# A change to a kernel

A Trainium2 kernel in raw Bass. Each change is traced through the code before it is run; then its result is given, and at the end why.

## The inputs

From the reference program:

~~~python
kernel_name = 'mk_gnn_resnorm_d4_gnn_r16_63c99c'
~~~

The reference program's inputs, by name, type and shape:

~~~text
x: float32 [6250, 64]
src: int32 [200000]
dst: int32 [200000]
edge_weight: float32 [200000]
edge_weight1: float32 [200000, 1]
L0_gnn_W: float32 [64, 128]
L0_gnn_b: float32 [64]
L2_gnn_W1: float32 [129, 64]
L2_gnn_b1: float32 [64]
L2_gnn_W2: float32 [64, 64]
L2_gnn_b2: float32 [64]
L3_gnn_W1_l: float32 [64, 128]
L3_gnn_b1: float32 [128]
L3_gnn_W1_r: float32 [64, 128]
L3_gnn_W2_l: float32 [128, 64]
L3_gnn_b2: float32 [64]
L3_gnn_W2_r: float32 [128, 64]
~~~

## The kernel

This version passes the check below. Parts that the changes do not touch are left out, as marked.

~~~python
from contextlib import ExitStack
import concourse.bass as bass
from concourse import mybir
F32 = mybir.dt.float32
BF16 = mybir.dt.bfloat16
F16 = mybir.dt.float16
I32 = mybir.dt.int32
ALU = mybir.AluOpType
ACT = mybir.ActivationFunctionType
AX = mybir.AxisListType
P = 128
Q = 125
D = 64
HID = 128
STEPS = 34
GNODES = 5
SLOTS = 256
EPS = 1e-5
PASSES = 6
L0, L1A, L1B, L2, L3A, L3B = range(PASSES)
def build_program(nc, x, src, dst, edge_w, edge_e, L0_W, L0_b, L2_W1, L2_b1, L2_W2, L2_b2,
                  L3_W1_l, L3_b1, L3_W1_r, L3_W2_l, L3_b2, L3_W2_r, out):
    N_NODES = x.shape[0]
    N_EDGES = src.shape[0]
    EPP = -(-N_EDGES // (P * 2 * STEPS)) * 2 * STEPS
    EDGES = P * EPP
    TAIL = N_EDGES - (P - 1) * EPP
    CHUNKS = EPP // STEPS
    PAIRS = CHUNKS // 2
    NPP = N_NODES // Q
    GT = 5
    GROUPS = NPP // GT
    BPP = 4
    BLK = EPP // BPP
    BLOCKS = P * BPP
    NO_NODE = 8191.0
    PART_ONE = 10
    RING = 11
    ZROWS = 23
    ZSTORES = EPP // ZROWS
    HALVES = SLOTS // P
    NGROUPS = N_NODES // GNODES
    GBLK = NGROUPS // Q
    COLS = NPP * GNODES
    BATCH = 5
    BT = BATCH * HALVES
    GPB = Q // GNODES
    ITG = 2 * GPB
    ITB = ITG // BATCH
    TURNS = NGROUPS // ITG
    BANK = 512
    BUILD_BANKS = 5
    FAR = 10000.0
    AROW = NPP * Q
    assert 0 < TAIL <= EPP and NPP * Q == N_NODES and GT * GROUPS == NPP and BPP * BLK == EPP
    assert ZSTORES * ZROWS == EPP and RING * BLK <= 2 * STEPS * D and GT * D <= BANK and N_NODES < NO_NODE
    assert NGROUPS * GNODES == N_NODES and GBLK * Q == NGROUPS and TURNS * ITG == NGROUPS
    assert GROUPS % 2 == 0 and COLS <= 256 and ITG % BUILD_BANKS == 0 and ITB % 2 == 0 and ZSTORES == 2 * (TURNS + GROUPS - 1)
    COUNTS, WEIGHTS = "counts", "weights"
    MATRIX = {L0: COUNTS, L1A: WEIGHTS, L1B: WEIGHTS, L3A: COUNTS, L3B: COUNTS}
    def dram(name, shape, dt=F32):
        return nc.dram_tensor(name, shape, dt, kind="Internal").ap()
    running = dram("running", (EDGES, D))
    running_w = dram("running_w", (EDGES, 1))
    first_rows = dram("first_rows", (EDGES + N_NODES, D))
    dst_blocks = dram("dst_blocks", (BLOCKS, BLK))
# ... lines 67 to 71 left out
    def tiles_of(table, g):
        return table.rearrange("(j q) d -> q j d", q=Q)[:, g * GT:(g + 1) * GT, :]
    with ExitStack() as ctx:
        def sb(name, shape, dt=F32):
            return ctx.enter_context(nc.sbuf_tensor(name, shape, dt))
        def sem(name):
            return ctx.enter_context(nc.semaphore(name))
        stream = sb("stream", [P, 3 * AROW])
        node_room = sb("node_room", [P, 3 * NPP * D])
        SETF = BT * P * 4 // 2 + BT * COLS // 2
        operand_room = sb("operand_room", [P, 2 * SETF])
        def in_room(room, at, n, dt=F32):
            words = n if dt in (F32, I32) else n // 2
            piece = room[:, at:at + words]
            return piece if dt == F32 else piece.bitcast(dt)
# ... lines 87 to 90 left out
        A_SLOT = {WEIGHTS: [0, 1, 2, 0, 1], COUNTS: [0, 1, 2, 3, 4]}
        CH = STEPS * D
# ... lines 93 to 98 left out
        tab1 = in_room(node_room, NPP * D, NPP * D).rearrange("p (j d) -> p j d", d=D)
        keep = in_room(node_room, 2 * NPP * D, NPP * D).rearrange("p (j d) -> p j d", d=D)
        tab0 = ends
        NT = NGROUPS * HALVES
        key_t = in_room(node_room, 0, NT)
        lo_t = in_room(node_room, NT, NT, BF16)
        wp_t = [in_room(node_room, NT + (i + 1) * NT // 2, NT, BF16) for i in range(3)]
        e_tmp = [in_room(node_room, i * EPP, EPP) for i in range(6)]
        onehot = [[in_room(operand_room, b * SETF + i * BT * P // 2, BT * P, BF16)
                   .rearrange("p (c t) -> p c t", t=BT) for i in range(4)] for b in range(2)]
        high = [in_room(operand_room, b * SETF + 2 * BT * P, BT * COLS, BF16)
                .rearrange("p (t c) -> p t c", c=COLS) for b in range(2)]
        group_rows = [in_room(operand_room, i * SLOTS, SLOTS) for i in range(6)]
        PART = NPP // 2
        DVE_SPLITS = (1, 3, 5, 7)
        SHARE = NPP - 10
        PWORDS = PART * 3 * D // 2
        parts = {k: [in_room(room, at, PART * 3 * D, BF16).rearrange("p (j c) -> p j c", c=3 * D)
                     for room, at in places]
                 for k, places in ((L0, ((operand_room, 0), (operand_room, PWORDS))),
                                   (L3A, ((operand_room, 0), (operand_room, PWORDS))),
                                   (L3B, ((operand_room, 2 * PWORDS), (node_room, 0))))}
        rest_l3 = in_room(node_room, PWORDS, GT * D).rearrange("p (j d) -> p j d", d=D)
        src_all = sb("src_all", [P, EPP], I32)
        same_all = sb("same_all", [P, EPP])
        w_all = sb("w_all", [P, EPP])
        idx_c = [sb(f"idx_c{s}", [P, STEPS], I32) for s in range(2)]
        same_c = [sb(f"same_c{s}", [P, STEPS]) for s in range(2)]
        w_c = [sb(f"w_c{s}", [P, STEPS]) for s in range(2)]
        state = sb("state", [P, D])
        dstate = sb("dstate", [P, D])
        xcur = sb("xcur", [P, NPP, D])
# ... lines 131 to 135 left out
        node_f, blk_f, cnt, upto, below, deg, has, dinv, norm, norm_has, tmpn, wend, wcarry = (
            sb(n, [P, NPP]) for n in ("node_f", "blk_f", "cnt", "upto", "below", "deg", "has", "dinv", "norm",
                                      "norm_has", "tmpn", "wend", "wcarry"))
# ... lines 139 to 153 left out
        low_iota = sb("low_iota", [P, P * BT], BF16).rearrange("p (c t) -> p c t", t=BT)
# ... lines 155 to 175 left out
        ps = ctx.enter_context(nc.psum_tensor("ps", [P, 8 * BANK], F32))
        def bank(b, n=1):
            return ps[:, b * BANK:(b + n) * BANK]
# ... lines 179 to 183 left out
        SUM_BANK = [0, 1, 2, 0, 1]
# ... lines 185 to 210 left out
        wdeg_rdy = sem("wdeg_rdy")
        norm_root = sem("norm_root")
# ... lines 213 to 221 left out
        group_ps = sem("group_ps")
# ... lines 223 to 225 left out
        pool_rdy = sem("pool_rdy")
# ... lines 227 to 259 left out
        tab_rdy = sem("tab_rdy")
# ... lines 261 to 268 left out
        WITH_CAT = (L0, L1B, L2, L3A)
        WITH_HID = (L3A,)
        WITH_LN = (L0, L1B, L2, L3B)
        TAB_DVE = (L0, L1A, L2, L3B)
        TAB_ACT = (L1B, L3A)
        GATHER = {"linear": (L2,), "gather": (L0, L1A, L1B, L2, L3A, L3B)}
        LINEAR = {m: tuple(k for k in range(PASSES) if k not in GATHER[m]) for m in GATHER}
        TO_DRAM = {m: tuple(k - 1 for k in GATHER[m] if k > 0) for m in GATHER}
        def count(users, k, g):
            return users.index(k) * GROUPS + g + 1
        def before(users, k):
            return sum(u < k for u in users)
        def steps3(tile):
            return tile.rearrange("p (t d) -> p t d", d=D)
        def frow3(s):
            return steps3(frow[:, s * CH:(s + 1) * CH])
        def ps3(p, w, n=GT):
            return p[0:Q, 0:n * w].rearrange("p (j d) -> p j d", d=w)
        def per_node(col, g, w=D):
            return col[0:Q, g * GT:(g + 1) * GT].unsqueeze(2).to_broadcast([Q, GT, w])
        def row_bc(i, n=GT):
            return rows[0:Q, i:i + 1, :].to_broadcast([Q, n, D])
        def grp(tile, g):
            return tile[0:Q, g * GT:(g + 1) * GT, :]
        def tab_out_of(k, mode):
            return tab0 if k == L1A and mode == "linear" else tab1
        def tab_in_of(k):
            return {L1A: tab1, L1B: tab0}[k]
        def split(eng, k, table, rest, lo, hi):
            half = parts[k][lo // PART]
            piece = [half[0:Q, lo % PART:lo % PART + hi - lo, i * D:(i + 1) * D] for i in range(3)]
            eng.tensor_copy(piece[0], table)
            eng.drain()
            eng.tensor_tensor(rest, table, piece[0], ALU.subtract)
            eng.drain()
            eng.tensor_copy(piece[1], rest)
            eng.drain()
            eng.tensor_tensor(rest, rest, piece[1], ALU.subtract)
            eng.drain()
            eng.tensor_copy(piece[2], rest)
            eng.drain()
            eng.sem_inc(parts_rdy, 1)
        def both(eng, run):
            eng.wait_ge(flag_rdy, 1)
            fits = eng.value_load(flag_i[0:1, 0:1], min_val=0, max_val=1)
            with eng.If(fits):
                run("linear")
            with eng.Else():
                run("gather")
            eng.drain()
        @block.sync
        def _(sp):
            def load_edges(tile, flat, signal):
                main = flat[0:(P - 1) * EPP].rearrange("(p t) -> p t", p=P - 1)
                sp.dma_start(tile[0:P - 1, :], main).then_inc(signal, 16)
                last = flat[(P - 1) * EPP:N_EDGES].rearrange("(p t) -> p t", p=1)
                sp.dma_start(tile[P - 1:P, 0:TAIL], last).then_inc(signal, 16)
# ... lines 326 to 329 left out
            load_edges(src_all, src, src_in)
            sp.dma_start(xcur[0:Q, :, :], x.rearrange("(j q) d -> q j d", q=Q)).then_inc(x_in, 16)
            sp.wait_ge(dst_float, 1)
            sp.dma_start(dst_blocks.rearrange("(p b) t -> p (b t)", p=P), dst_all[:, :]).then_inc(dblk_out, 16)
# ... lines 334 to 349 left out
            for tile, at in ((gstart, 0), (gend, GNODES)):
                groups = edges_upto[at:at + N_NODES].rearrange("(b q r) -> q b r", q=Q, r=GNODES)
                sp.dma_start(tile[0:Q, :], groups[:, :, 0], allow_slow_non_contiguous=True).then_inc(below_in, 16)
            flat_first = first_rows[0:EDGES, :].rearrange("(p t) d -> p (t d)", p=P)
            def zero_first(n):
                sp.dma_start(flat_first[:, bass.ds(n * (ZROWS * D), ZROWS * D)], zeros[:, :]).then_inc(zero_out, 16)
            def store_matrices():
                with sp.Fori(0, TURNS) as i:
                    for b in range(2):
                        sp.wait_ge(evac, i * ITG + (BUILD_BANKS + (b + 1) * GPB))
                        for what in (WEIGHTS, COUNTS):
                            to = a_dram[what].rearrange("j p c -> p j c")[:, bass.ds(i * 2 + b, 1), :]
                            sp.dma_start(to, stage[what][b][:, :].unsqueeze(1)).then_inc(stage_out[b], 16)
                        zero_first(i * 2 + b)
                    for b in range(2):
                        sp.wait_ge(stage_out[b], (i + 1) * 32)
                        sp.sem_inc(stage_free, 1)
# ... lines 367 to 387 left out
            def store(k, s, pair):
                rows_of = running.rearrange("(p t) d -> p (t d)", p=P)
                sp.wait_ge(summed[k], 2 * pair + s + 1)
                source = frow[:, s * CH:(s + 1) * CH] if k == L2 else msg[s][:, :]
                sp.dma_start(rows_of[:, bass.ds((2 * pair + s) * CH, CH)], source).then_inc(stored[k][s], 16)
            def load_first(s, pair):
                sp.dma_start(frow[:, s * CH:(s + 1) * CH],
                             flat_first[:, bass.ds((2 * pair + s) * CH, CH)]).then_inc(frow_in[s], 16)
            def store_nodes(k, g, mode):
                if k in TO_DRAM[mode]:
                    if k in TAB_DVE:
                        sp.wait_ge(tab_rdy, count(TAB_DVE, k, g))
                    else:
                        sp.wait_ge(prod_tab, count(TAB_ACT, k, g))
                    source = xcur if k == L2 else tab_out_of(k, mode)
                    sp.dma_start(tiles_of(tables[k + 1], g), grp(source, g)).then_inc(tab_out, 16)
                if k == L1B:
                    sp.wait_ge(drow_rdy, g + 1)
                    sp.dma_start(tiles_of(dst_table, g), grp(keep, g)).then_inc(drow_out, 16)
                if k == L3B:
                    sp.wait_ge(tab_rdy, count(TAB_DVE, k, g))
                    sp.dma_start(tiles_of(out, g), grp(xcur, g)).then_inc(out_done, 16)
            def run(mode):
                if mode == "linear":
                    store_matrices()
                else:
                    with sp.Fori(0, ZSTORES) as n:
                        zero_first(n)
                for k in range(PASSES):
                    if k in GATHER[mode]:
                        if k == L2:
                            load_edges(w_all, edge_e, e_in)
                            sp.wait_ge(scattered, 16 * NPP)
                            sp.wait_ge(b0_in, 16)
                            sp.dma_start(steps3(flat_first)[:, 0, :], b0row[:, :]).then_inc(b0_out, 16)
                            sp.wait_ge(b0_out, 16)
                            load_first(0, 0)
                            load_first(1, 0)
                        with sp.Fori(0, PAIRS - 1) as pair:
                            for s in range(2):
                                store(k, s, pair)
                                if k == L2:
                                    sp.wait_ge(stored[k][s], pair * 16 + 16)
                                    load_first(s, pair + 1)
                        for s in range(2):
                            store(k, s, PAIRS - 1)
                        for g in range(GROUPS):
                            store_nodes(k, g, mode)
                    else:
                        load_a(k, 0)
                        if k in (L1B, L3B):
                            for g in range(1, GROUPS):
                                load_a(k, g)
                                store_nodes(k, g - 1, mode)
                            store_nodes(k, GROUPS - 1, mode)
                        else:
                            with sp.Fori(1, GROUPS) as g:
                                load_a(k, g)
                                if k == L1A:
                                    for n in range(2):
                                        zero_first(g * 2 + (2 * TURNS - 2 + n))
                sp.wait_ge(out_done, 16 * GROUPS)
                sp.wait_ge(zero_out, 16 * ZSTORES)
            both(sp, run)
        @block.gpsimd
        def _(pool):
            def numbers(tile, pattern):
                return pool.iota(tile, pattern=pattern, base=0, channel_multiplier=0)
            pool.memset(dst_int[:, :], int(NO_NODE)).then_inc(filled, 1)
# ... lines 457 to 480 left out
            def gather_weights():
                pool.wait_ge(pack_out, 16 * 7)
                pool.wait_ge(end_rdy, 1)
                for j in range(NPP):
                    pool.indirect_dma_start(wend[0:Q, j:j + 1], None, running_w[:, :],
                                            bass.IndirectOffsetOnAxis(end_i[0:Q, j:j + 1], 0)).then_inc(wend_in, 16)
            def gather_groups():
                for b in range(GBLK):
                    if b >= 2:
                        pool.wait_ge(group_ps, b - 1)
                    for i in range(3):
                        pool.indirect_dma_start(group_rows[(b % 2) * 3 + i][0:Q, :], None, packed[i][:, :],
                                                bass.IndirectOffsetOnAxis(gstart_i[0:Q, b:b + 1], 0))\
                            .then_inc(group_in, 16)
                    pool.wait_ge(group_in, 48 * (b + 1))
            def build_part():
                with pool.Fori(0, TURNS) as i:
                    for bt in range(ITB):
                        pool.wait_ge(lo_rdy, i * ITB + (bt + 1))
                        pool.sem_inc(pool_go, 1)
                        wp = wp_t[2][:, bass.ds(i * (ITB * BT) + bt * BT, BT)]
                        pool.tensor_tensor(onehot[bt % 2][3], onehot[bt % 2][0],
                                           wp.unsqueeze(1).to_broadcast([P, P, BT]), ALU.mult).then_inc(pool_rdy, 1)
            def gather_chunk(k, s):
                for t in range(STEPS):
                    pool.indirect_dma_start(steps3(msg[s])[:, t, :], None, tables[k][:, :],
                                            bass.IndirectOffsetOnAxis(idx_c[s][:, t:t + 1], 0))\
                        .then_inc(gathered[k][s], 16)
            def run(mode):
                if mode == "linear":
                    gather_groups()
                    build_part()
                    pool.wait_ge(ops_rdy, TURNS * ITB)
                    pool.wait_ge(grp_done, 2 * BATCH + NGROUPS)
                    split(pool, L0, xcur[0:Q, SHARE:NPP, :], tab1[0:Q, SHARE:NPP, :], SHARE, NPP)
                gather_weights()
                for k in GATHER[mode]:
                    if k == L2:
                        pool.wait_ge(zero_out, 16 * ZSTORES)
                        for j in range(NPP):
                            if j % GT == 0:
                                pool.wait_ge(drow_rdy, j // GT + 1)
                            pool.indirect_dma_start(first_rows[:, :],
                                                    bass.IndirectOffsetOnAxis(start_i[0:Q, j:j + 1], 0),
                                                    keep[0:Q, j, :], None).then_inc(scattered, 16)
                        pool.wait_ge(drow_out, 16 * GROUPS)
                        pool.indirect_dma_start(b0row[:, :], None, dst_table[:, :],
                                                bass.IndirectOffsetOnAxis(first_i[:, 0:1], 0)).then_inc(b0_in, 16)
                    if k > 0:
                        pool.wait_ge(tab_out, 16 * GROUPS * (TO_DRAM[mode].index(k - 1) + 1))
                    for s in range(2):
                        pool.wait_ge(aux_rdy[k], s + 1)
                        gather_chunk(k, s)
                    if mode == "linear":
                        numbers(spill.bitcast(I32), [[Q, NPP], [1, Q]]).then_inc(spill_num, 1)
                    with pool.Fori(0, PAIRS - 1) as pair:
                        for s in range(2):
                            if k == L2:
                                pool.wait_ge(msg_used, pair * 2 + (s + 1))
                            else:
                                pool.wait_ge(stored[k][s], (pair + 1) * 16)
                            pool.wait_ge(aux_rdy[k], pair * 2 + (s + 3))
                            pool.sem_inc(pool_go, 1)
                            gather_chunk(k, s)
                    for s in range(2):
                        pool.wait_ge(stored[k][s], 16 * PAIRS)
                    if GATHER[mode].index(k):
                        pool.wait_ge(joined, GATHER[mode].index(k) * GROUPS)
                    for j in range(NPP):
                        pool.indirect_dma_start(ends[0:Q, j, :], None, running[:, :],
                                                bass.IndirectOffsetOnAxis(end_i[0:Q, j:j + 1], 0))\
                            .then_inc(ends_in[j // GT], 16)
                if mode == "linear":
                    for g in range(GROUPS):
                        if g in DVE_SPLITS:
                            continue
                        pool.wait_ge(tab_rdy, count(TAB_DVE, L2, g))
                        split(pool, L3A, grp(xcur, g), grp(tab1, g), g * GT, (g + 1) * GT)
                    for g in range(GROUPS):
                        pool.wait_ge(prod_tab, count(TAB_ACT, L3A, g))
                        split(pool, L3B, grp(tab1, g), rest_l3[0:Q], g * GT, (g + 1) * GT)
            both(pool, run)
        @block.scalar
        def _(act):
# ... lines 565 to 578 left out
            def copy_out():
                act.sem_inc(evac, BUILD_BANKS)
                act.sem_inc(stage_free, 2)
                with act.Fori(0, TURNS) as i:
                    for gi in range(ITG):
                        b, at = gi // GPB, (gi % GPB) * GNODES
                        if gi % GPB == 0:
                            act.wait_ge(stage_free, i * 2 + (b + 1))
                        act.wait_ge(grp_done, i * ITG + (2 * BATCH + gi + 1))
                        for what, col in ((COUNTS, 0), (WEIGHTS, 256)):
                            place = stage[what][b].rearrange("p (h q) -> p h q", q=Q)[:, :, at:at + GNODES]
                            psum = bank(gi % BUILD_BANKS)[:, col:col + COLS].rearrange("p (h r) -> p h r", r=GNODES)
                            ins = act.copy(place, psum)
                        ins.then_inc(evac, 1)
            def aux(k, s, pair):
                at = bass.ds((2 * pair + s) * STEPS, STEPS)
                if k in (L1A, L1B, L2):
                    act.copy(w_c[s][:, :], w_all[:, at])
                act.copy(same_c[s][:, :], same_all[:, at])
                act.copy(idx_c[s][:, :], src_all[:, at])
                act.drain()
                act.sem_inc(aux_rdy[k], 1)
            def root(k, g):
                act.wait_ge(var_rdy, count(WITH_LN, k, g))
                act.activation(std[0:Q, :], var[0:Q, :], ACT.Sqrt, bias=eps1[0:Q, :], scale=1.0 / D)\
                   .then_inc(std_rdy, 1)
            def nodes(k, g, mode):
# ... lines 606 to 617 left out
                    kr = D if k in (L1B, L2) else 2 * D
                    act.wait_ge(turned, count(WITH_CAT, k, g))
                    if (k, g) != (WITH_CAT[0], 0):
                        act.wait_ge(prod, count(WITH_CAT, k, g) - 1)
                    act.copy(catT[0:kr, :, 0:Q], ps_t[0:kr, 0:GT * P].rearrange("p (j c) -> p j c", c=P)[:, :, 0:Q])\
                       .then_inc(turned_sb, 1)
                if k in WITH_HID:
                    act.wait_ge(hid_ps, count(WITH_HID, k, g))
                    act.activation(hidT[:, :, 0:Q], ps_t[:, 0:GT * P].rearrange("p (j c) -> p j c", c=P)[:, :, 0:Q],
                                   ACT.Relu, bias=b3[:, :]).then_inc(hid_sb, 1)
                if k in TAB_ACT:
                    act.wait_ge(prod, count(WITH_CAT, k, g))
                    act.copy(grp(tab1, g), ps3(ps_o, 2 * D)[:, :, 0:D]).then_inc(prod_tab, 1)
                if k in (L0, L2, L3B):
                    root(k, g)
            def run(mode):
                if mode == "linear":
                    copy_out()
                act.wait_ge(wdeg_rdy, 1)
                act.activation(norm[0:Q, :], tmpn[0:Q, :], ACT.Sqrt).then_inc(norm_root, 1)
                for k in range(PASSES):
                    if k in GATHER[mode]:
                        if GATHER[mode].index(k):
                            act.wait_ge(summed[k - 1], CHUNKS)
                        if k == L2:
                            act.wait_ge(e_in, 32)
                        aux(k, 0, 0)
                        aux(k, 1, 0)
                        with act.Fori(0, PAIRS - 1) as pair:
                            for s in range(2):
                                act.wait_ge(summed[k], pair * 2 + (s + 1))
                                aux(k, s, pair + 1)
                    for g in range(GROUPS):
                        nodes(k, g, mode)
            act.wait_ge(src_in, 32)
            both(act, run)
        @block.tensor
        def _(pe):
# ... lines 656 to 661 left out
            for j in range(NPP):
                ins = pe.matmul(bank(3)[0:Q, j:j + 1], spill[:, j, :], last_w[:, :], start=True, stop=True)
            ins.then_inc(wspill, 1)
            pe.wait_ge(gmax_rdy, 1)
            pe.transpose(bank(2)[0:1, 0:Q], gmax[0:Q, :], ident[0:Q, 0:Q]).then_inc(gmax_ps, 1)
            pe.wait_ge(w0_rdy, 1)
            def turn_groups():
                for b in range(GBLK):
                    pe.wait_ge(group_rdy, b + 1)
                    if b:
                        pe.wait_ge(group_used, b)
                    for i in range(3):
                        for h in range(HALVES):
                            ins = pe.transpose(ps_pack[i][:, h * Q:(h + 1) * Q],
                                               group_rows[(b % 2) * 3 + i][0:Q, h * P:(h + 1) * P], ident[0:Q, 0:Q])
                    ins.then_inc(group_ps, 1)
            def build():
                pe.sem_inc(grp_done, 2 * BATCH)
                with pe.Fori(0, TURNS) as i:
                    for gi in range(ITG):
                        bt, s = gi // BATCH, (gi // BATCH) % 2
                        if gi % BATCH == 0:
                            pe.wait_ge(ops_rdy, i * ITB + (bt + 1))
                            pe.wait_ge(pool_rdy, i * ITB + (bt + 1))
                        pe.wait_ge(evac, i * ITG + (gi + 1))
                        out_bank = bank(gi % BUILD_BANKS)
# ... lines 688 to 691 left out
                        for t in tiles:
                            for part in range(3):
                                ins = pe.matmul(out_bank[:, 256:256 + COLS], onehot[s][1 + part][:, :, t],
                                                high[s][:, t, :], start=(t, part) == (tiles[0], 0),
                                                stop=(t, part) == (tiles[-1], 2))
                        ins.then_inc(grp_done, 1)
            def dense(k, g, between=()):
                what = MATRIX[k]
                lin = before(LINEAR["linear"], k)
                for b in range(GT):
# ... lines 702 to 708 left out
                    for h in range(NPP):
# ... lines 710 to 713 left out
                        else:
                            ins = pe.matmul(ps_sum[SUM_BANK[b]][0:D, 0:Q], tab_in_of(k)[0:Q, h, :], a[0:Q, h, :],
                                            start=h == 0, stop=h == NPP - 1)
                    ins.then_inc(dense_done, 1)
                    if b < len(between):
                        between[b]()
            def turn(k, g, back=0):
                m = (L1A, L1B).index(k) * GROUPS - back
                pe.wait_ge(sums_sb, g + (m + 1))
                if not (isinstance(g, int) and g + m == 0):
                    pe.wait_ge(sums_taken, g + m)
                pe.sem_inc(pe_go, 1)
                for b in range(GT):
                    ins = pe.transpose(bank(3)[0:Q, b * D:(b + 1) * D], sumT[0:D, b, 0:Q], ident[0:D, 0:D])
                ins.then_inc(sums_turned, 1)
            def carry(k, g, mode):
                n = GATHER[mode].index(k) * GROUPS + g
                pe.wait_ge(summed[k], CHUNKS)
                if k == L2 and mode == "linear":
                    pe.wait_ge(spill_rdy, 2)
                if n >= 2:
                    pe.wait_ge(joined, n - 1)
                for j in range(GT):
                    ins = pe.matmul(ps_spill[n % 2][0:Q, j * D:(j + 1) * D], spill[:, g * GT + j, :], state[:, :],
                                    start=True, stop=True)
                ins.then_inc(spilled, 1)
            def node_steps(k, g, mode, back=0):
                done = g + ((WITH_CAT.index(k) * GROUPS if k in WITH_CAT else 0) - back)
                first = isinstance(g, int) and done == 0
                kr = D if k in (L1B, L2) else 2 * D
                def turn_rows():
                    pe.wait_ge(cat_rdy, done + 1)
                    if not first:
                        pe.wait_ge(turned_sb, done)
                    pe.sem_inc(pe_go, 1)
                    for j in range(GT):
                        ins = pe.transpose(ps_t[0:kr, j * P:j * P + Q], cat[0:Q, j, 0:kr], ident[0:Q, 0:Q])
                    ins.then_inc(turned, 1)
                def hidden():
                    pe.wait_ge(turned_sb, done + 1)
                    ps_tt = ps_t[:, 0:GT * P].rearrange("p (j c) -> p j c", c=P)
                    for lo, hi in ((0, 4), (4, GT)):
                        ins = pe.matmul(ps_tt[:, lo:hi, 0:Q], w3[:, :], catT[:, lo:hi, 0:Q], start=True, stop=True)
                    ins.then_inc(hid_ps, 1)
                def product():
                    if k in WITH_HID:
                        pe.wait_ge(hid_sb, g + (1 - back))
                    else:
                        pe.wait_ge(turned_sb, done + 1)
                    if not first:
                        pe.wait_ge(prod_used, done)
                    for j in range(GT):
                        if k == L0:
# ... lines 767 to 774 left out
                        else:
                            ins = pe.matmul(ps_o[0:Q, j * P:(j + 1) * P], hidT[:, j, 0:Q], w3lr[:, :],
                                            start=True, stop=True)
                    ins.then_inc(prod, 1)
                steps = [lambda: turn(k, g, back)] if k in (L1A, L1B) and mode == "linear" else []
                if k in WITH_CAT:
                    steps += [turn_rows, hidden, product] if k in WITH_HID else [turn_rows, product]
                return steps
            def run(mode):
                if mode == "linear":
                    turn_groups()
                    build()
                for k in range(PASSES):
                    if k in GATHER[mode]:
                        carry(k, 0, mode)
                        carry(k, 1, mode)
                        for g in range(GROUPS):
                            for step in node_steps(k, g, mode):
                                step()
                            if g + 2 < GROUPS:
                                carry(k, g + 2, mode)
                    else:
                        if MATRIX[k] == COUNTS:
                            pe.wait_ge(parts_rdy, {L0: 3, L3A: 3 + GROUPS, L3B: 3 + 2 * GROUPS}[k])
                        else:
                            pe.wait_ge(tab_rdy, (TAB_DVE.index(k - 1) + 1) * GROUPS)
                        dense(k, 0)
                        peeled = 2 if k in (L0, L1A) else 1
                        for g in range(1, peeled):
                            dense(k, g, node_steps(k, g, mode, back=1))
                        with pe.Fori(peeled, GROUPS) as g:
                            dense(k, g, node_steps(k, g, mode, back=1))
                        for step in node_steps(k, GROUPS - 1, mode):
                            step()
            both(pe, run)
        @block.vector
        def _(v):
# ... lines 812 to 842 left out
            def divide():
                v.wait_ge(src_in, 32)
                v.tensor_copy(fsrc, src_all[:, :])
                v.drain()
                v.tensor_scalar(hi, fsrc, 1.0 / Q, None, ALU.mult)
                v.drain()
                v.tensor_copy(hi_int, hi)
                v.drain()
                v.tensor_copy(hi, hi_int)
                v.drain()
                v.scalar_tensor_tensor(lo, hi, -float(Q), fsrc, ALU.mult, ALU.add)
                v.drain()
            def correct():
                v.tensor_scalar(off, lo, 0.0, None, ALU.is_lt)
                v.tensor_scalar(hd, lo, float(Q), None, ALU.is_ge)
                v.drain()
                v.tensor_tensor(off, hd, off, ALU.subtract)
                v.drain()
                v.tensor_tensor(hi, hi, off, ALU.add)
                v.scalar_tensor_tensor(lo, off, -float(Q), lo, ALU.mult, ALU.add)
                v.drain()
                v.scalar_tensor_tensor(hd, hi, float(GNODES), dst_all[:, :], ALU.mult, ALU.add)
            def running_weights():
                v.wait_ge(w_in, 32)
                v.tensor_tensor_scan(run_w, same_all[:, :], w_all[:, :], 0.0, ALU.mult, ALU.add)
                v.drain()
                v.tensor_copy(last_w[:, :], run_w[:, EPP - 1:EPP])
                v.drain()
                v.wait_ge(filled, 4)
                v.sem_inc(pack_rdy, 1)
            def fill_spill(n):
                v.wait_ge(spill_num, n)
                v.tensor_scalar(spill, spill.bitcast(I32), last_f[:, :], cont[:, 0:1], ALU.is_equal, ALU.mult)\
                 .then_inc(spill_rdy, 1)
# ... lines 877 to 879 left out
            for j in range(NPP):
# ... lines 881 to 891 left out
                if j == 32:
                    fill_spill(1)
            def n(tile):
                return tile[0:Q, :]
            v.scalar_tensor_tensor(n(upto), n(blk_f), float(BLK), n(cnt), ALU.mult, ALU.add).then_inc(upto_rdy, 1)
            v.drain()
            v.tensor_scalar(n(tmpn), n(upto), -1.0, 0.0, ALU.add, ALU.max)
            v.drain()
            v.tensor_copy(n(end_i), n(tmpn)).then_inc(end_rdy, 1)
            v.wait_ge(below_in, 48)
            v.tensor_tensor(n(deg), n(upto), n(below), ALU.subtract)
# ... lines 903 to 931 left out
            v.sem_inc(flag_rdy, 1)
            def norms():
                v.wait_ge(wend_in, 16 * NPP)
                v.tensor_tensor(n(wend), n(wend), n(wcarry), ALU.add)
                v.drain()
                v.tensor_tensor(n(wend), n(wend), n(has), ALU.mult)
                v.drain()
                v.tensor_scalar(n(tmpn), n(wend), 1.0, None, ALU.max).then_inc(wdeg_rdy, 1)
                v.wait_ge(norm_root, 1)
                v.reciprocal(n(norm), n(norm))
                v.drain()
                v.tensor_tensor(n(norm_has), n(norm), n(has), ALU.mult)
                v.drain()
            def keys():
                def t3(tile, b, h=None):
                    piece = tile.rearrange("p (g h) -> p g h", h=HALVES)[:, b * Q:(b + 1) * Q, :]
                    return piece.rearrange("p g h -> p h g")
                for b in range(GBLK):
# ... lines 950 to 956 left out
                    v.sem_inc(group_rdy, 1)
                    v.wait_ge(group_ps, b + 1)
                    p3 = [p[:, 0:HALVES * Q].rearrange("p (h g) -> p h g", g=Q) for p in ps_pack]
                    rest = junk[:, 0:HALVES * Q].rearrange("p (h g) -> p h g", g=Q)
                    v.tensor_copy(t3(key_t, b), p3[0])
                    v.tensor_copy(t3(lo_t, b), p3[1])
                    v.tensor_copy(t3(wp_t[0], b), p3[2])
                    v.drain()
                    v.tensor_tensor(rest, p3[2], t3(wp_t[0], b), ALU.subtract)
                    v.drain()
                    v.sem_inc(group_used, 1)
                    v.tensor_copy(t3(wp_t[1], b), rest)
                    v.drain()
                    v.tensor_tensor(rest, rest, t3(wp_t[1], b), ALU.subtract)
                    v.drain()
                    v.tensor_copy(t3(wp_t[2], b), rest)
                    v.drain()
            def one_hot():
                with v.Fori(0, TURNS) as i:
                    for bt in range(ITB):
                        s, at = bt % 2, bass.ds(i * (ITB * BT) + bt * BT, BT)
                        v.wait_ge(grp_done, i * ITG + (bt + 1) * BATCH)
                        v.tensor_tensor(onehot[s][0], low_iota, lo_t[:, at].unsqueeze(1).to_broadcast([P, P, BT]),
                                        ALU.is_equal).then_inc(lo_rdy, 1)
                        for t in range(BT):
                            col = bass.ds(i * (ITB * BT) + (bt * BT + t), 1)
                            v.tensor_scalar(high[s][:, t, :], high_iota[:, 0:COLS], key_t[:, col], None,
                                            ALU.is_equal)
                        v.drain()
                        for part in range(2):
                            v.tensor_tensor(onehot[s][1 + part], onehot[s][0],
                                            wp_t[part][:, at].unsqueeze(1).to_broadcast([P, P, BT]), ALU.mult)
                        v.drain()
                        v.sem_inc(ops_rdy, 1)
            def chunk(k, s, pair):
                m = steps3(msg[s])
                v.wait_ge(aux_rdy[k], pair * 2 + (s + 1))
                if k == L2:
                    f = frow3(s)
                    v.wait_ge(frow_in[s], (pair + 1) * 16)
                    for t in range(STEPS):
                        v.scalar_tensor_tensor(f[:, t, :], dstate[:, :] if t == 0 else f[:, t - 1, :],
                                               same_c[s][:, t:t + 1], f[:, t, :], ALU.mult, ALU.add)
                        v.drain()
                    v.tensor_copy(dstate[:, :], f[:, STEPS - 1, :])
                    v.drain()
                    for t in range(STEPS):
                        v.scalar_tensor_tensor(f[:, t, :], rows[:, ROW_E, :], w_c[s][:, t:t + 1], f[:, t, :],
                                               ALU.mult, ALU.add)
                    v.drain()
                v.wait_ge(gathered[k][s], (pair + 1) * (16 * STEPS))
                if k in (L1A, L1B):
                    v.tensor_tensor(m, m, w_c[s][:, :].unsqueeze(2).to_broadcast([P, STEPS, D]), ALU.mult)
                    v.drain()
                if k == L2:
                    v.tensor_tensor(f, m, f, ALU.add).then_inc(msg_used, 1)
                    v.drain()
                    m = f
                    v.tensor_scalar(m, m, 0.0, None, ALU.max)
                    v.drain()
                for t in range(STEPS):
                    v.scalar_tensor_tensor(m[:, t, :], state[:, :] if t == 0 else m[:, t - 1, :],
                                           same_c[s][:, t:t + 1], m[:, t, :], ALU.mult, ALU.add)
                    v.drain()
                v.tensor_copy(state[:, :], m[:, STEPS - 1, :])
                v.drain()
                v.sem_inc(summed[k], 1)
# ... lines 1024 to 1038 left out
            def join(k, g, mode):
                m = GATHER[mode].index(k)
                v.wait_ge(ends_in[g], 16 * GT * (m + 1))
                v.wait_ge(spilled, m * GROUPS + g + 1)
                v.tensor_tensor(total[g % 2][0:Q], grp(ends, g), ps3(ps_spill[(m * GROUPS + g) % 2], D), ALU.add)
                v.drain()
                v.sem_inc(joined, 1)
                to_cat(k, g)
            def take_sums(k, g):
                if MATRIX[k] == WEIGHTS:
                    v.wait_ge(sums_turned, (L1A, L1B).index(k) * GROUPS + g + 1)
                    v.tensor_copy(total[g % 2][0:Q], ps3(bank(3), D)).then_inc(sums_taken, 1)
                for b in range(GT if MATRIX[k] == COUNTS else 0):
                    v.wait_ge(dense_done, before(LINEAR["linear"], k) * NPP + g * GT + b + 1)
                    v.tensor_reduce(total[g % 2][0:Q, b, :],
                                    ps_sum[SUM_BANK[b]][0:Q, 0:3 * D].rearrange("p (c d) -> p d c", d=D),
                                    AX.X, ALU.add).then_inc(dense_used, 1)
                v.drain()
                to_cat(k, g)
            def layernorm(k, g):
                rq, sqq, st = r[0:Q], sq[0:Q], stat[0:Q]
                bc = stat[0:Q, :].unsqueeze(2).to_broadcast([Q, GT, D])
                v.tensor_reduce(st, rq, AX.X, ALU.add)
                v.drain()
                v.tensor_scalar(st, st, -1.0 / D, None, ALU.mult)
                v.drain()
                v.tensor_tensor(rq, rq, bc, ALU.add)
                v.drain()
                v.tensor_tensor(sqq, rq, rq, ALU.mult)
                v.drain()
                v.tensor_reduce(var[0:Q], sqq, AX.X, ALU.add).then_inc(var_rdy, 1)
                v.wait_ge(std_rdy, count(WITH_LN, k, g))
                v.reciprocal(st, std[0:Q])
                v.drain()
                v.tensor_tensor(grp(xcur, g), rq, bc, ALU.mult)
                v.drain()
            def finish(k, g, mode):
                tot, rq, sqq = total[g % 2][0:Q], r[0:Q], sq[0:Q]
                if k == L0:
                    v.wait_ge(prod, count(WITH_CAT, k, g))
                    v.tensor_tensor(rq, ps3(ps_o, D), grp(keep, g), ALU.add)
                    v.drain()
                    v.sem_inc(prod_used, 1)
                    layernorm(k, g)
                    v.tensor_tensor(grp(tab1, g), grp(xcur, g), per_node(norm, g), ALU.mult)
                    v.drain()
                    v.sem_inc(tab_rdy, 1)
                elif k == L1A:
                    v.tensor_tensor(tot, tot, per_node(norm_has, g), ALU.mult)
                    v.drain()
                    if g == 0 and k - 1 in TO_DRAM[mode]:
                        v.wait_ge(tab_out, 16 * GROUPS)
                    v.tensor_tensor(grp(tab_out_of(k, mode), g), tot, per_node(norm, g), ALU.mult)
                    v.tensor_tensor(grp(keep, g), tot, grp(xcur, g), ALU.add)
                    v.drain()
                    v.sem_inc(tab_rdy, 1)
                elif k == L1B:
                    v.tensor_tensor(rq, tot, per_node(norm_has, g), ALU.mult)
                    v.drain()
                    v.tensor_tensor(rq, rq, grp(keep, g), ALU.add)
                    v.drain()
                    v.scalar_tensor_tensor(rq, rq, 1.0 / 3.0, grp(xcur, g), ALU.mult, ALU.add)
# ... lines 1101 to 1133 left out
            def dst_half(g):
                v.wait_ge(prod_tab, count(TAB_ACT, L1B, g))
                v.tensor_tensor(grp(keep, g), ps3(ps_o, 2 * D)[:, :, D:2 * D], row_bc(ROW_B1), ALU.add)
                v.drain()
                v.sem_inc(prod_used, 1)
                v.sem_inc(drow_rdy, 1)
            def run(mode):
                if mode == "linear":
                    keys()
                    one_hot()
                if mode == "linear":
                    v.wait_ge(grp_done, 2 * BATCH + NGROUPS)
                    v.wait_ge(pool_rdy, TURNS * ITB)
                    for lo, hi in ((0, PART), (PART, SHARE)):
                        split(v, L0, xcur[0:Q, lo:hi, :], tab1[0:Q, lo:hi, :], lo, hi)
                v.tensor_tensor(keep[0:Q], xcur[0:Q], row_bc(ROW_B0, NPP), ALU.add)
                v.drain()
                norms()
                for k in range(PASSES):
                    if k in GATHER[mode]:
                        m = GATHER[mode].index(k)
                        if m:
                            v.wait_ge(spilled, m * GROUPS)
                        v.memset(state[:, :], 0.0)
                        v.memset(dstate[:, :], 0.0)
                        v.drain()
                        for s in range(2):
                            chunk(k, s, 0)
                        if mode == "linear":
                            fill_spill(2)
                        with v.Fori(1, PAIRS) as pair:
                            for s in range(2):
                                chunk(k, s, pair)
                        join(k, 0, mode)
                    for g in range(GROUPS):
                        if k in GATHER[mode]:
                            if g + 1 < GROUPS:
                                join(k, g + 1, mode)
                        else:
                            take_sums(k, g)
                        finish(k, g, mode)
                        if k == L1B:
                            dst_half(g)
            both(v, run)
MAX_GROUP = SLOTS
_INS = ["x", "src", "dst", "edge_weight", "edge_weight1", "L0_gnn_W", "L0_gnn_b", "L2_gnn_W1", "L2_gnn_b1",
        "L2_gnn_W2", "L2_gnn_b2", "L3_gnn_W1_l", "L3_gnn_b1", "L3_gnn_W1_r", "L3_gnn_W2_l", "L3_gnn_b2",
        "L3_gnn_W2_r"]
def kernel(**inputs):
# ... lines 1183 to 1187 left out
    for name in _INS:
# ... lines 1189 to 1192 left out
        args.append(nc.dram_tensor(f"in_{name}", a.shape, mybir.dt.from_np(a.dtype), kind="ExternalInput").ap())
    out = nc.dram_tensor("out_x", arrays["in_x"].shape, F32, kind="ExternalOutput").ap()
# ... lines 1195 to 1197 left out
~~~

## The check

Each version is built for the chip and then run in the instruction-level simulator with its race detector on. The run must end, and the outputs must be finite and agree with the reference within bounds. A version can fail by a data race, a semaphore race, a deadlock, NaN or inf, wrong values, a read of memory that it has not written, or a refusal by the build. The simulator fills memory that was never written with NaN and refuses most reads of bytes that still belong to an earlier tile.

## Change 1, to the kernel above

~~~diff
--- before.py
+++ after.py
@@ -48,6 +48,7 @@
     ITG = 2 * GPB
     ITB = ITG // BATCH
     TURNS = NGROUPS // ITG
+    DVE_COLS = 53
     BANK = 512
     BUILD_BANKS = 5
     FAR = 10000.0
@@ -111,6 +112,7 @@
         group_rows = [in_room(operand_room, i * SLOTS, SLOTS) for i in range(6)]
         PART = NPP // 2
         DVE_SPLITS = (1, 3, 5, 7)
+        NORM_AT = 4
         SHARE = NPP - 10
         PWORDS = PART * 3 * D // 2
         parts = {k: [in_room(room, at, PART * 3 * D, BF16).rearrange("p (j c) -> p j c", c=3 * D)
@@ -498,9 +500,12 @@
                     for bt in range(ITB):
                         pool.wait_ge(lo_rdy, i * ITB + (bt + 1))
                         pool.sem_inc(pool_go, 1)
-                        wp = wp_t[2][:, bass.ds(i * (ITB * BT) + bt * BT, BT)]
-                        pool.tensor_tensor(onehot[bt % 2][3], onehot[bt % 2][0],
-                                           wp.unsqueeze(1).to_broadcast([P, P, BT]), ALU.mult).then_inc(pool_rdy, 1)
+                        at = bass.ds(i * (ITB * BT) + bt * BT, BT)
+                        for part, lo in ((1, DVE_COLS), (2, 0)):
+                            ins = pool.tensor_tensor(
+                                onehot[bt % 2][1 + part][:, lo:Q, :], onehot[bt % 2][0][:, lo:Q, :],
+                                wp_t[part][:, at].unsqueeze(1).to_broadcast([P, Q - lo, BT]), ALU.mult)
+                        ins.then_inc(pool_rdy, 1)
             def gather_chunk(k, s):
                 for t in range(STEPS):
                     pool.indirect_dma_start(steps3(msg[s])[:, t, :], None, tables[k][:, :],
@@ -630,11 +635,12 @@
                     act.copy(grp(tab1, g), ps3(ps_o, 2 * D)[:, :, 0:D]).then_inc(prod_tab, 1)
                 if k in (L0, L2, L3B):
                     root(k, g)
+                if k == L0 and g == NORM_AT:
+                    act.wait_ge(wdeg_rdy, 1)
+                    act.activation(norm[0:Q, :], tmpn[0:Q, :], ACT.Sqrt).then_inc(norm_root, 1)
             def run(mode):
                 if mode == "linear":
                     copy_out()
-                act.wait_ge(wdeg_rdy, 1)
-                act.activation(norm[0:Q, :], tmpn[0:Q, :], ACT.Sqrt).then_inc(norm_root, 1)
                 for k in range(PASSES):
                     if k in GATHER[mode]:
                         if GATHER[mode].index(k):
@@ -972,11 +978,16 @@
                     v.tensor_copy(t3(wp_t[2], b), rest)
                     v.drain()
             def one_hot():
+                v.wait_ge(group_ps, GBLK)
+                for tile in onehot[0] + onehot[1]:
+                    v.memset(tile[:, Q:P, :], 0.0)
+                v.drain()
                 with v.Fori(0, TURNS) as i:
                     for bt in range(ITB):
                         s, at = bt % 2, bass.ds(i * (ITB * BT) + bt * BT, BT)
                         v.wait_ge(grp_done, i * ITG + (bt + 1) * BATCH)
-                        v.tensor_tensor(onehot[s][0], low_iota, lo_t[:, at].unsqueeze(1).to_broadcast([P, P, BT]),
+                        v.tensor_tensor(onehot[s][0][:, 0:Q, :], low_iota[:, 0:Q, :],
+                                        lo_t[:, at].unsqueeze(1).to_broadcast([P, Q, BT]),
                                         ALU.is_equal).then_inc(lo_rdy, 1)
                         for t in range(BT):
                             col = bass.ds(i * (ITB * BT) + (bt * BT + t), 1)
@@ -984,8 +995,9 @@
                                             ALU.is_equal)
                         v.drain()
                         for part in range(2):
-                            v.tensor_tensor(onehot[s][1 + part], onehot[s][0],
-                                            wp_t[part][:, at].unsqueeze(1).to_broadcast([P, P, BT]), ALU.mult)
+                            cols = (Q, DVE_COLS)[part]
+                            v.tensor_tensor(onehot[s][1 + part][:, 0:cols, :], onehot[s][0][:, 0:cols, :],
+                                            wp_t[part][:, at].unsqueeze(1).to_broadcast([P, cols, BT]), ALU.mult)
                         v.drain()
                         v.sem_inc(ops_rdy, 1)
             def chunk(k, s, pair):
@@ -1080,9 +1092,13 @@
                     v.drain()
                     v.sem_inc(prod_used, 1)
                     layernorm(k, g)
-                    v.tensor_tensor(grp(tab1, g), grp(xcur, g), per_node(norm, g), ALU.mult)
-                    v.drain()
-                    v.sem_inc(tab_rdy, 1)
+                    if g == NORM_AT:
+                        norms()
+                    if g >= NORM_AT:
+                        for done in range(g + 1) if g == NORM_AT else (g,):
+                            v.tensor_tensor(grp(tab1, done), grp(xcur, done), per_node(norm, done), ALU.mult)
+                        v.drain()
+                        v.sem_inc(tab_rdy, g + 1 if g == NORM_AT else 1)
                 elif k == L1A:
                     v.tensor_tensor(tot, tot, per_node(norm_has, g), ALU.mult)
                     v.drain()
@@ -1148,7 +1164,6 @@
                         split(v, L0, xcur[0:Q, lo:hi, :], tab1[0:Q, lo:hi, :], lo, hi)
                 v.tensor_tensor(keep[0:Q], xcur[0:Q], row_bc(ROW_B0, NPP), ALU.add)
                 v.drain()
-                norms()
                 for k in range(PASSES):
                     if k in GATHER[mode]:
                         m = GATHER[mode].index(k)
~~~

### Trace

1. Hunks in order.
- `DVE_COLS = 53` and `NORM_AT = 4`: a column split and a group index.
- `build_part`: Pool now writes `onehot[s][2]` columns 53..124 and `onehot[s][3]` columns 0..124; one `pool_rdy` increment follows the pair.
- ACT: the `wdeg_rdy` wait and the Sqrt into `norm` move from the top of `run` to `nodes(L0, 4)`, after `root`.
- `one_hot`: a `group_ps` wait, eight memsets of columns 125..127, and the equality limited to 125 columns. DVE multiplies part 0 on 125 columns and part 1 on 53.
- `finish` L0: `norms()` runs at group 4, where `tab1` is written for groups 0..4 and `tab_rdy` rises by 5. Later groups add 1 each.
- The early `norms()` call in the vector `run` is removed.

2. Sizes. `EPP` is a multiple of 68 and `EPP = 23 * ZSTORES`, with `ZSTORES = 2*(TURNS+GROUPS-1)`. NPP = 50 satisfies this: GROUPS 10, COLS 250, NGROUPS 1250, GBLK 10, ITG 50, ITB 10, TURNS 25, ZSTORES 68, EPP 1564. Here BT = 10, PART = 25 and SHARE = 40. Group 4 exists, so `norms()` does run.

3. Is every column of each onehot tile written? Each tile is [P,128,10]. Tile 0 gets 0..124 from the equality. Tile 1 gets 0..124 from DVE with `part` 0. Tile 2 gets 0..52 from DVE and 53..124 from Pool, whose tuple `(1, DVE_COLS)` gives `onehot[..][2]` and `wp_t[1]`. Tile 3 gets 0..124 from Pool with `wp_t[2]`. Columns 125..127 of all eight tiles come from `for tile in onehot[0] + onehot[1]`. The matmul `onehot[s][1 + part][:, :, t]` therefore reads 128 written columns. The count matmuls sit in left-out lines; whichever columns of tile 0 they take, all are written.

4. Do the DVE and Pool ranges in tile 2 touch? DVE ends at element 530, byte 1060, and Pool starts at byte 1060 and ends at 2500. The memset covers bytes 2500..2559. The three ranges are disjoint and aligned to the bf16 element. Broadcast shapes are [P,72,10], [P,125,10] and [P,53,10], matching the slices. Pool operands are all SBUF, so the ban on Pool in PSUM is not met, and both inputs of each operation start at partition 0.

5. Do the memsets hit live bytes? `group_rows` occupies words 0..1535 of `operand_room`; onehot[0] tiles 0..2 occupy words 0..1919. The memset of tile 0 hits words 625..639, inside `group_rows[2]`. Its last readers are PE transposes, signalled by `ins.then_inc(group_ps, 1)` for each block. `v.wait_ge(group_ps, GBLK)` requires 10, the last block. Gathers into these rows precede those transposes through `group_in` and `group_rdy`. Earlier PE work, such as the spill matmuls, also precedes them on PE; the Trainium skill's page on TensorE says matmuls complete in program order. Other aliases in the left-out allocation lines cannot be checked. The question closes on the visible users.

6. Build ring, n = global batch number. DVE waits `grp_done >= 5(n+1)`, and the counter starts at 10.
- n=0 needs 5 and n=1 needs 10, so both pass at once.
- n=2 needs 15: five groups finished, which is all of batch 0, the last reader of set 0.
- n=125 (i=12, bt=5) needs 630, meaning 620 groups or batches 0..123; set 1 was last used by 123.
- n=249 needs 1250, meaning 1240 groups or batches 0..247.

PE ran batch n-2 only after `pe.wait_ge(pool_rdy, i * ITB + (bt + 1))`, so Pool's reads of `onehot[s][0]` for n-2 are over too. Pool writes batch n after `lo_rdy >= n+1`, an increment DVE makes behind its `grp_done` wait. Pool's enlarged writes are thus ordered behind PE's reads.

7. Can `pool_rdy` fire while the first Pool product is unfinished? Only the second instruction carries the increment. The Trainium skill's GPSIMD page warns that consecutive Pool instructions are no barrier between cores, but each core starts N+1 after finishing its share of N, and completion requires all eight cores with writes drained. When the second completes, every core has finished its share of the first. The second does not read the first's output, so the stale-read warning does not apply. Closed.

8. Who writes `wp_t[1]` for Pool? `v.tensor_copy(t3(wp_t[1], b), rest)` in `keys`, followed by drains, all before the first `lo_rdy`. When is it overwritten? DVE's L0 split writes `tab1` after `v.wait_ge(pool_rdy, TURNS * ITB)`, which is 250, the final value. Pool's own split waits `grp_done` 1260; PE reached that only after pool_rdy 250 and ops_rdy 250. Closed.

9. Does the moved Sqrt deadlock? On ACT: `root(L0,4)` waits var_rdy 5, gives std_rdy 5, then waits wdeg_rdy 1. On DVE: `layernorm(L0,4)` gives var_rdy 5 and waits std_rdy 5, then `norms()` waits wend_in 800, gives wdeg_rdy and waits norm_root 1. ACT's root comes before its wait, so the handshakes interleave in the same order. The `wend_in` gathers are issued before Pool's pass loop and need `pack_out`, `end_rdy` and, in linear mode, the build and Pool's split. None of these needs L0's `tab_rdy` in a printed line.

10. Gather mode: DVE runs `join(0,5)` before `finish(0,4)`. It needs spilled 6, from PE `carry(0,5)` issued after the steps of group 3, which ask nothing of `norms()`. ACT copies for group 4 occur before its wait. Groups 0..3 need no `norm` in `layernorm`. The hidden `to_cat` and the head of `nodes` cannot be inspected for such a use.

11. Does batching `tab_rdy` block anyone? The values become 0,0,0,0,5,6,7,8,9,10. SP's `store_nodes(0,0)` waits 1 and passes at 5, when all five groups are drained. Pool waits `tab_out` only for k=1. PE in linear L1A waits `tab_rdy` 10. The total of 10 keeps L1A counts at 11 and above. No printed DVE wait in L0 depends on these stores.

12. Are the delayed inputs intact? At group 4, `xcur` groups 0..4 were each written by `layernorm` with a drain, and no other L0 step writes them. `norm` is read after `v.wait_ge(norm_root, 1)`, the reciprocal and a drain. `tmpn` is written with `wdeg_rdy` attached and read once by ACT. `wcarry` and `has` are made before the branch. `tab1` groups 0..3 are scratch from the split until then; `parts_rdy` 3, which PE awaits before dense L0, orders Pool's scratch use ahead of the DVE rewrite. `norm_has` is first needed in L1A.

13. Did removing early `norms()` drop an ordering other buffers used? It held DVE behind `pack_out`. In gather mode Pool still passes `pack_out` in `gather_weights` before filling `msg`, and DVE touches `msg` after `gathered`. In linear mode DVE's first L0 results follow PE, which follows all three splits. `keep` was already written before the removed call. ACT's L0 copies follow PE signals. Closed for printed lines.

14. Values: the multiplicands are unchanged, and rows 125..127 of the matrix are zero while dense reads `a[0:Q]`. The same products feed the same accumulation. The riskiest new access is the split write of `onehot[s][2]`, closed by PE's paired waits on `ops_rdy` and `pool_rdy`. The second risk is the moved Sqrt, closed by `root` preceding the `wdeg_rdy` wait. No fault is found; hidden aliases and hidden waits remain the doubt. The forecast is a pass.

Verdict before the run: it passes the check (chance of passing: 90 in 100).

### Result

The version passed the check.

## Why change 1 passed

A near version deadlocked:

~~~text
DeadlockException: Deadlock detected!
simulate(): machine quiescent with 29 timeline(s) still parked — deadlock:
  Core 0: ACT waits for DVE, DVE waits for PE, PE waits for ACT.
  The program has branches, so an instruction said to be still to come may never run.
  Core 0: ACT is stuck at I-6809 (Activation, kernel.py:642): wdeg_rdy (Sem136) is 0 and must be >= 1. DVE I-15186 (TensorScalarPtr, k
~~~

From that version to this one:

~~~diff
--- before.py
+++ after.py
@@ -636,9 +636,10 @@
                 if k in (L0, L2, L3B):
                     root(k, g)
+                if k == L0 and g == NORM_AT:
+                    act.wait_ge(wdeg_rdy, 1)
+                    act.activation(norm[0:Q, :], tmpn[0:Q, :], ACT.Sqrt).then_inc(norm_root, 1)
             def run(mode):
                 if mode == "linear":
                     copy_out()
-                act.wait_ge(wdeg_rdy, 1)
-                act.activation(norm[0:Q, :], tmpn[0:Q, :], ACT.Sqrt).then_inc(norm_root, 1)
                 for k in range(PASSES):
                     if k in GATHER[mode]:
~~~

The easiest place to break is the square root handshake. `norms()` now runs inside `finish` at L0, group 4, so `wdeg_rdy` rises only after DVE has gone through L0's groups 0 to 4. Those groups need ACT first: `pe.wait_ge(turned_sb, done + 1)` waits for ACT's `catT` copy, `v.wait_ge(prod, count(WITH_CAT, k, g))` waits for PE, and `layernorm` waits for `std_rdy` from `root`.

The near version still had `act.wait_ge(wdeg_rdy, 1)` at the top of ACT's `run`, ahead of every L0 copy. Its message shows that ring: ACT waits for DVE, DVE for PE, PE for ACT, with ACT stuck because `wdeg_rdy` "is 0 and must be >= 1". The message does not print the DVE and PE waits; likely they are `prod` and `turned_sb`.

In the passing version `if k == L0 and g == NORM_AT:` stands after `root(k, g)`. ACT has then issued its work for groups 0 to 4, so DVE can reach the `wdeg_rdy` increment, and ACT answers with `norm_root`. The deciding rule comes from the code: an in-order engine must not wait for a signal whose producer needs that engine's later instructions.

The split of `onehot[s][2]` is kept right by disjoint columns and PE's two waits, on `ops_rdy` and `pool_rdy`.

On a chip. No chip run of this version is shown, and a pass in the simulator leaves that open.

The trace in hindsight. The forecast was right. Step 9 decided it, by ordering `var_rdy` 5, `std_rdy` 5, `wdeg_rdy` 1 and `norm_root` 1; it ranked the moved Sqrt second, while the near run shows it was the place that breaks.

Step 11 is false in "Pool waits `tab_out` only for k=1": the code has `if k > 0:`, so Pool waits for every gathered pass above 0, k=1 to 5 in gather mode and L2 in linear mode. The conclusion stands, since the first group of stores still gets its `tab_rdy`.

Step 13 is false in "ACT's L0 copies follow PE signals" for gather mode: the copies in `aux(0, 0, 0)` and `aux(0, 1, 0)` wait for no PE signal, and the moved `wdeg_rdy` wait used to stand ahead of them. In the printed lines they now follow only `src_in` and `flag_rdy`.

Steps 3, 5, 10 and 12 touch left-out lines (count matmuls, aliases, `to_cat`, the head of `nodes`, the making of `has` and `wcarry`). The pass settles them for the mode and inputs simulated; the other branch is not shown as run.

To carry over. When a producer of a semaphore is moved later into a loop, check that each engine waiting on it has first issued the work the producer's new position depends on, and where it has not, move the wait with it.
